# A change to a kernel

A Trainium2 kernel in Tile for eight cores. Each change is traced through the code before it is run; then its result is given, and at the end why.

## The inputs

From the reference program:

~~~python
kernel_name = 'mk_prb_d2_jaxref_r8_4d9aff'
~~~

The reference program's inputs, by name, type and shape, before any split over the cores:

~~~text
L0_attn_x: bfloat16 [4, 1024, 256]
L0_attn_w_dq: bfloat16 [256, 96]
L0_attn_g_q: bfloat16 [96]
L0_attn_w_uq: bfloat16 [96, 3072]
L0_attn_w_dkv: bfloat16 [256, 64]
L0_attn_w_kr: bfloat16 [256, 64]
L0_attn_g_kv: bfloat16 [64]
L0_attn_w_uk: bfloat16 [64, 2048]
L0_attn_w_uv: bfloat16 [64, 2048]
L0_attn_w_o: bfloat16 [2048, 256]
L0_ffn_W0: bfloat16 [1024, 256]
L0_ffn_bias0: bfloat16 [1024]
L0_ffn_W1: bfloat16 [256, 1024]
L0_ffn_bias1: bfloat16 [256]
L1_attn_W_q: bfloat16 [256, 256]
L1_attn_W_kv: bfloat16 [256, 256]
L1_attn_W_o: bfloat16 [256, 256]
L1_ffn_gate_w: bfloat16 [256, 768]
L1_ffn_up_w: bfloat16 [256, 768]
L1_ffn_down_w: bfloat16 [768, 256]
L1_ffn_gate_scale: bfloat16 [768]
L1_ffn_up_scale: bfloat16 [768]
L1_ffn_down_scale: bfloat16 [256]
~~~

## The kernel

This version passes the check below.

~~~python
import numpy as np
import ml_dtypes
import concourse.bass as bass
from concourse import mybir
F = mybir.ActivationFunctionType
A = mybir.AluOpType
AX = mybir.AxisListType
BF = mybir.dt.bfloat16
F32 = mybir.dt.float32
NPBF = ml_dtypes.bfloat16
SCALE = 192.0 ** -0.5
ET = mybir.EngineType
PACK = [[0], [1], [7, 2], [3, 6], [5, 4]]
PITCH = 704
def _offsets():
    off = {}
    for g, js in enumerate(PACK):
        o = 0
        for j in js:
            off[j] = (g, o)
            o += 512 - 64 * j
    return off
OFF = _offsets()
def input_shard_spec():
    e = ("core_a", "core_b", "hbm")
    return {
        "L0_attn_x": (("core_a", "core_b"), None, None),
        "L0_attn_w_uq": (None, e),
        "L0_attn_w_uk": (None, e),
        "L0_attn_w_uv": (None, e),
        "L0_attn_w_o": (e, None),
        "L0_ffn_W0": (e, None),
        "L0_ffn_W1": (None, e),
        "L1_ffn_gate_w": (None, e),
        "L1_ffn_up_w": (None, e),
        "L1_ffn_down_w": (None, e),
        "L1_ffn_down_scale": (e,),
    }
def _consts():
    c = {}
    c["ident"] = np.eye(128, dtype=np.float32).astype(NPBF)
    m = np.zeros((2, 128, 64), np.float32)
    for r in range(2):
        m[r] = np.arange(128)[:, None] <= 64 * r + np.arange(64)[None, :]
    d = 64
    inv = 1.0 / 10000.0 ** (np.arange(0, d, 2, dtype=np.float32) / d)
    fr = np.outer(np.arange(1024, dtype=np.float32), inv)
    cos, sin = np.cos(fr), np.sin(fr)
    rk = np.concatenate([cos, cos, -sin, sin], axis=1)
    c["ropek"] = rk.reshape(8, 128, 128).transpose(1, 0, 2).reshape(128, 1024).astype(NPBF)
    C = np.concatenate([cos, cos], axis=1).T
    S = np.concatenate([-sin, sin], axis=1).T
    tq = np.zeros((2, 128, 2, 512), np.float32)
    for r in range(2):
        pos = (np.arange(8)[:, None] * 128 + r * 64 + np.arange(64)[None, :]).reshape(-1)
        tq[r, 0:64, 0] = C[:, pos]
        tq[r, 64:128, 0] = C[:, pos]
        tq[r, 0:64, 1] = S[:, pos]
        tq[r, 64:128, 1] = S[:, pos]
    c["byr"] = np.concatenate([tq.reshape(2, 128, 1024), m], axis=2).astype(NPBF)
    n = np.arange(16)
    R = np.zeros((16, 8))
    I = np.zeros((16, 8))
    R[:, 0] = 0.25
    I[:, 0] = 0.25 * (-1.0) ** n
    for k in range(1, 8):
        R[:, k] = np.sqrt(2) / 4 * np.cos(2 * np.pi * k * n / 16)
        I[:, k] = np.sqrt(2) / 4 * np.sin(2 * np.pi * k * n / 16)
    dft = np.zeros((128, 2, 8, 8))
    for h in range(8):
        dft[16 * h:16 * h + 16, 0, h] = R
        dft[16 * h:16 * h + 16, 1, h] = I
    HR = np.zeros((16, 8))
    HI = np.zeros((16, 8))
    HX = np.zeros((16, 8))
    HR[:, 0] = 1 / 16
    HI[:, 0] = (-1.0) ** n / 16
    for k in range(1, 8):
        t = 2 * np.pi * k * n / 16
        HR[:, k] = np.cos(t) / 16
        HI[:, k] = -np.cos(t) / 16
        HX[:, k] = np.sin(t) / 16
    idft = np.zeros((128, 3, 8, 8))
    for h in range(8):
        for i, H in enumerate((HR, HI, HX)):
            idft[16 * h:16 * h + 16, i, h] = H
    ind = np.zeros((128, 4, 8), np.float32)
    for t in range(4):
        ind[:64, t, 2 * t] = 1
        ind[64:, t, 2 * t + 1] = 1
    tri = np.arange(128)[None, :] >= np.arange(128)[:, None]
    c["misc"] = np.concatenate([dft.reshape(128, 128), idft.reshape(128, 192), ind.reshape(128, 32), tri, np.kron(np.eye(16), np.ones((8, 8)))], axis=1).astype(NPBF)
    sel = np.zeros((8, 8, 8, 8, 64), np.float32)
    for p in range(8):
        r = p & 1
        for j in range(8):
            for jp in range(8):
                if jp < 2 * (j // 2):
                    sel[p, p, jp, j] = 1
                if jp < j or (jp == j and r == 1):
                    sel[p, p ^ 1, jp, j] = 1
    sel = sel.reshape(8, 8, 2, 4, 512).transpose(0, 1, 3, 2, 4).reshape(8, 32, 1024)
    c["sel"] = sel.astype(NPBF)
    return c
def kernel(tc, ins, outs):
    nc = tc.nc
    V, S_, T, G, SP = nc.vector, nc.scalar, nc.tensor, nc.gpsimd, nc.sync
    out = outs[0]
    cst = {k: nc.inline_tensor(v, name="c_" + k) for k, v in _consts().items()}
    i = lambda n: ins[n]
    pid = SP.partition_id()
    r = SP.snap(pid % 2, min_val=0, max_val=1)
    pidv = SP.snap(pid, min_val=0, max_val=7)
    rv = V.snap(V.partition_id() % 2, min_val=0, max_val=1)
    with tc.sbuf_pool(name="w", bufs=1) as w, tc.sbuf_pool(name="d", bufs=2) as dp, tc.psum_pool(name="ps", bufs=1) as ps:
        def wt(name, shape, dt=BF):
            return w.tile(shape, dt, name=name)
        def tmp(name, shape, dt=BF, bufs=2):
            return dp.tile(shape, dt, name=name, tag=name, bufs=bufs)
        def psS():
            return ps.tile([128, 2, 512], F32, name="psS", tag="S", bufs=2)
        def psO(shape):
            return ps.tile(shape, F32, name="psO", tag="O", bufs=2)
        def psM(shape=[128, 512]):
            return ps.tile(shape, F32, name="psM", tag="m", bufs=2)
        def psMb():
            return ps.tile([128, 1024], BF, name="psMb", tag="m", bufs=2)
        AW = wt("AW", [96, 8, 384])
        CW = wt("CW", [128, 8, 960])
        GU = wt("GU", [128, 4, 768])
        BS = [wt(f"BS{h}", [32, 256]) for h in range(2)]
        ALL = [wt(f"ALL{t}", [128, 8, 256]) for t in range(4)]
        msched = tc.manual_schedule(engines={ET.PE, ET.Activation, ET.DVE, ET.Pool, ET.SP})
        msched.__enter__()
        XK = wt("XK", [128, 8, 256])
        xv = i("L0_attn_x")[0].rearrange("(j p) d -> p j d", p=128)
        wuq = wt("wuq", [96, 2, 192])
        wuk = wt("wuk", [64, 256])
        ident = wt("ident", [128, 128])
        wl = wt("wl", [128, 2, 224])
        rk = wt("rk", [128, 8, 128])
        SP.dma_start(out=XK[:, 0:4], in_=xv[:, 0:4])
        SP.dma_start(out=wuq[:].rearrange("l h c -> l (h c)"), in_=i("L0_attn_w_uq")[:, :])
        SP.dma_start(out=XK[:, 4:8], in_=xv[:, 4:8])
        S_.preload_act_table_set("natural_log_exp_and_others")
        S_.dma_start(out=ident[:], in_=cst["ident"][:, :])
        SP.dma_start(out=wuk[:], in_=i("L0_attn_w_uk")[:, :])
        for a, b, n in ((64, 128, "dkv"), (0, 64, "kr"), (128, 224, "dq")):
            SP.dma_start(out=wl[:, :, a:b], in_=i("L0_attn_w_" + n).rearrange("(k p) n -> p k n", p=128))
        S_.dma_start(out=rk[:].rearrange("p j d -> p (j d)"), in_=cst["ropek"][:, :])
        rows = wt("rows", [22, 128])
        V.memset(rows[:], 0.0)
        gkv = i("L0_attn_g_kv").rearrange("(o n) -> o n", o=1)
        G.dma_start(out=rows[0:1, 0:96], in_=i("L0_attn_g_q").rearrange("(o n) -> o n", o=1))
        G.dma_start(out=rows[1:2, 0:64], in_=gkv)
        G.dma_start(out=rows[1:2, 64:128], in_=gkv)
        G.dma_start(out=rows[2:10, :], in_=i("L0_ffn_bias0").rearrange("(n p) -> n p", p=128))
        G.dma_start(out=rows[10:16, :], in_=i("L1_ffn_gate_scale").rearrange("(n p) -> n p", p=128))
        G.dma_start(out=rows[16:22, :], in_=i("L1_ffn_up_scale").rearrange("(n p) -> n p", p=128))
        byr = wt("byr", [128, 1088])
        SP.dma_start(out=byr[:], in_=cst["byr"][bass.ds(r, 1)].rearrange("o p f -> (o p) f"))
        rq = byr[:, 0:1024].rearrange("p (a f) -> p a f", a=2)
        mask = byr[:, 1024:1088]
        w0 = wt("w0", [128, 256])
        SP.dma_start(out=w0[:], in_=i("L0_ffn_W0")[:, :])
        w1 = wt("w1", [128, 2, 128])
        SP.dma_start(out=w1[:], in_=i("L0_ffn_W1").rearrange("(k p) n -> p k n", p=128))
        wuv = wt("wuv", [64, 256])
        SP.dma_start(out=wuv[:], in_=i("L0_attn_w_uv")[:, :])
        wo = wt("wo", [128, 2, 256])
        SP.dma_start(out=wo[:], in_=i("L0_attn_w_o").rearrange("(h c) n -> c h n", c=128))
        gud = wt("gud", [128, 576])
        for q, n in enumerate(("gate", "up")):
            SP.dma_start(out=gud[:, 192 * q:192 * q + 192].rearrange("p (k n) -> p k n", k=2), in_=i(f"L1_ffn_{n}_w").rearrange("(k p) n -> p k n", p=128))
        SP.dma_start(out=gud[:, 384:576].rearrange("p (k n) -> p k n", k=6), in_=i("L1_ffn_down_w").rearrange("(k p) n -> p k n", p=128))
        dsc = wt("dsc", [128, 32])
        SP.dma_start(out=dsc[:], in_=i("L1_ffn_down_scale").rearrange("(o n) -> o n", o=1).broadcast_to([128, 32]))
        misc = wt("misc", [128, 608])
        SP.dma_start(out=misc[:], in_=cst["misc"][:, :])
        Wqk = wt("Wqk", [128, 3, 2, 256])
        for a, n in enumerate(("q", "kv", "o")):
            SP.dma_start(out=Wqk[:, a], in_=i("L1_attn_W_" + n).rearrange("(k p) n -> p k n", p=128))
        XO = wt("XO", [128, 4, 256])
        xov = i("L0_attn_x")[0].rearrange("(t s two c) d -> two s c t d", s=2, two=2, c=64)
        for s in range(2):
            SP.dma_start(out=XO[64 * s:64 * s + 64], in_=xov[bass.ds(r, 1), s].rearrange("o c t d -> (o c) t d"))
        b1 = wt("b1", [128, 256])
        SP.dma_start(out=b1[:], in_=i("L0_ffn_bias1").rearrange("(o n) -> o n", o=1).broadcast_to([128, 256]))
        sel = wt("sel", [32, 2, 512])
        SP.dma_start(out=sel[:].rearrange("p a f -> p (a f)"), in_=cst["sel"][bass.ds(pidv, 1)].rearrange("o p f -> (o p) f"))
        coll = tc.collective(replica_groups=[list(range(8))], shared_outs=[AW[:], CW[:], GU[:], BS[0][:], BS[1][:]] + [a[:] for a in ALL], sems=9)
        cc = coll.__enter__()
        def share(k, dst, src, pat):
            inc = cc.remote_dma_broadcast_einops(dst, src, remote_sem=cc.sems[k], repeat=pat)
            cc.wait_inc(cc.sems[k], inc, acquire=[dst])
        P = [wt(f"P{b}", [128, 5, 2, PITCH]) for b in range(2)]
        KV = wt("KV", [128, 8, 130])
        epsl = wt("epsl", [128, 2], F32)
        V.memset(epsl[:, 0:1], 1e-5)
        V.memset(epsl[:, 1:2], 1e-6)
        ones = wt("ones", [96, 96])
        V.memset(ones[:], 1.0)
        V.memset(KV[:, :, 128:129], 1.0)
        for b in range(2):
            V.memset(P[b][:, :, :, 0:64], 0.0)
        def rsqrt(dst, src, scale, eps, shape):
            t = tmp(f"ln{shape[1]}", shape, F32)
            if eps is None:
                S_.activation(t[:], src, F.Ln, scale=scale)
            else:
                S_.activation(t[:], src, F.Ln, scale=scale, bias=epsl[:, eps:eps + 1])
            S_.activation(dst, t[:], F.Exp, scale=-0.5)
        st = wt("st", [128, 8, 6], F32)
        mv = wt("mv", [128, 8, 2], F32)
        rs = wt("rs", [128, 8], F32)
        vec = wt("vec", [128, 22], F32)
        gk1 = wt("gk1", [128, 1], F32)
        xn = wt("xn", [128, 8, 256])
        xnT = wt("xnT", [128, 2, 1024])
        xoT = wt("xoT", [128, 2, 512])
        rkk = wt("rkk", [128, 8], F32)
        ssk = wt("ssk", [128, 8], F32)
        KT = wt("KT", [128, 1024])
        mineA = wt("mineA", [96, 384])
        uT = wt("uT", [128, 320])
        qlT = wt("qlT", [96, 512])
        lats = {}
        def stats(js):
            for j in js:
                V.bn_stats(st[:, j], XK[:, j])
        def aggr(js):
            for j in js:
                V.bn_aggr(mv[:, j], st[:, j])
        def normalise(E, js):
            for j in js:
                E.tensor_scalar(xn[:, j], XK[:, j], mv[:, j, 0:1], rs[:, j:j + 1], A.subtract, A.mult)
        def transp(h):
            for k in range(2):
                pt = psMb()
                ptv = pt[:, 0:512].rearrange("p (j c) -> p j c", j=4)
                for j in range(4 * h, 4 * h + 4):
                    T.transpose(ptv[:, j - 4 * h], xn[:, j, k * 128:(k + 1) * 128], ident[:])
                S_.copy(xnT[:, k, 512 * h:512 * h + 512], pt[:, 0:512])
        def own(h):
            V.tensor_copy(xoT[:, :, 256 * h:256 * h + 256].rearrange("p k (j o c) -> p k j o c", j=4, o=1),
                          xnT[:, :, 512 * h:512 * h + 512].rearrange("p k (j two c) -> p k j two c", j=4, two=2)[:, :, :, bass.ds(rv, 1)])
        def latents(h):
            lats[h] = psS()[:, 0]
            lv = lats[h].rearrange("p (j c) -> p j c", j=4)
            for jj in range(4):
                j = 4 * h + jj
                for k in range(2):
                    T.matmul(lv[:, jj], xnT[:, k, j * 128:(j + 1) * 128], wl[:, k, 0:128], start=(k == 0), stop=(k == 1))
        def keys(h):
            lv = lats[h].rearrange("p (j c) -> p j c", j=4)
            hs = slice(4 * h, 4 * h + 4)
            sq = tmp("sqk", [128, 4, 64])
            S_.activation(sq[:], lv[:, :, 64:128], F.Square)
            t1 = tmp("t1", [128, 4, 64])
            t2 = tmp("t2", [128, 4, 64])
            V.tensor_tensor(t1[:], lv[:, :, 0:64], rk[:, hs, 0:64], A.mult)
            V.tensor_reduce(ssk[:, hs], sq[:], AX.X, A.add)
            V.tensor_tensor(t2[:, :, 0:32], lv[:, :, 32:64], rk[:, hs, 64:96], A.mult)
            V.tensor_tensor(t2[:, :, 32:64], lv[:, :, 0:32], rk[:, hs, 96:128], A.mult)
            rsqrt(rkk[:, hs], ssk[:, hs], 1.0 / 64, 1, [128, 4])
            V.tensor_tensor(KV[:, hs, 0:64], t1[:], t2[:], A.add)
            V.tensor_tensor(KV[:, hs, 64:128], lv[:, :, 64:128], rkk[:, hs].unsqueeze(2).broadcast_to([128, 4, 64]), A.mult)
        def keysT(h):
            pt = psMb()
            for jj in range(4):
                T.transpose(pt[:, jj * 128:(jj + 1) * 128], KV[:, 4 * h + jj, 0:128], ident[:])
            S_.activation(KT[:, 512 * h:512 * h + 512], pt[:, 0:512], F.Copy, scale=gk1[:])
        qls, qsqs = {}, {}
        def q_lat(h):
            qls[h] = psO([128, 512])
            for k in range(2):
                T.matmul(qls[h][0:96, 0:256], wl[:, k, 128:224], xoT[:, k, 256 * h:256 * h + 256], start=(k == 0), stop=(k == 1))
            qsqs[h] = tmp("qsq", [96, 256])
            S_.activation(qsqs[h][:], qls[h][0:96, 0:256], F.Square)
        def q_norm(h):
            qs = psM()
            T.matmul(qs[0:96, 0:256], ones[:], qsqs[h][:], start=True, stop=True)
            rqq = tmp("rqq", [96, 256], F32)
            S_.activation(rqq[:], qs[0:96, 0:256], F.Ln, scale=1.0 / 96, bias=epsl[0:96, 1:2])
            S_.activation(rqq[:], rqq[:], F.Exp, scale=-0.5)
            V.scalar_tensor_tensor(qlT[:, 256 * h:256 * h + 256], qls[h][0:96, 0:256], vec[0:96, 0:1], rqq[:], A.mult, A.mult)
        Q = wt("Q", [128, 8, 2, 512])
        oT = wt("oT", [128, 8, 512])
        rec = wt("rec", [128, 16, 4], F32)
        tt_ = {}
        def q_pe(p, c=slice(0, 512), E=None):
            t12 = tmp("t12", [128, 2, 512])
            prs = []
            for a in range(2):
                pr = psM()
                T.matmul(pr[:, 0:c.stop - c.start], AW[:, p, 128 * a:128 * a + 128], qlT[:, c], start=True, stop=True)
                prs.append(pr)
            for a in range(2):
                V.tensor_tensor(t12[:, a, c], prs[a][:, 0:c.stop - c.start], rq[:, a, c], A.mult)
            for hh in range(2):
                (E or G).tensor_tensor(Q[0:64, p, hh, c], t12[64 * hh:64 * hh + 64, 0, c], t12[64 * hh:64 * hh + 64, 1, c], A.add)
        def q_ab(p):
            ab = psM()
            T.matmul(ab[:], AW[:, p, 256:384], qlT[:], start=True, stop=True)
            S_.copy(Q[64:128, p, 0], ab[0:64])
            V.tensor_copy(Q[64:128, p, 1], ab[64:128])
        def scores(p, g):
            Pb = P[p % 2]
            js = PACK[g]
            sp = psS()
            n = 0
            for j in js:
                N = 512 - 64 * j
                for hh in range(2):
                    T.matmul(sp[:, hh, n:n + N], KT[:, j * 128:(j + 1) * 128], Q[:, p, hh, 64 * j:512], start=True, stop=True)
                n += N
            S_.activation(Pb[:, g, :, 64:64 + n], sp[:, :, 0:n], F.Exp, scale=SCALE)
            if len(js) == 1:
                v = Pb[:, g, :, 64:128]
                V.tensor_tensor(v, v, mask.unsqueeze(1).broadcast_to([128, 2, 64]), A.mult)
            else:
                d = 512 - 64 * js[0]
                v = Pb[:, g, :, 64:64 + 2 * d].rearrange("p h (b c) -> p h b c", b=2)[:, :, :, 0:64]
                V.tensor_tensor(v, v, mask.unsqueeze(1).unsqueeze(1).broadcast_to([128, 2, 2, 64]), A.mult)
        def pv(p, hh):
            Pb = P[p % 2]
            O = psO([128, 4, 65])
            for t in range(4):
                for j in range(2 * t + 2):
                    g, o = OFF[j]
                    c0 = 64 + o + 128 * t - 64 * j
                    T.matmul(O[:, t], Pb[:, g, hh, c0:c0 + 128], KV[:, j, 64:129], start=(j == 0), stop=(j == 2 * t + 1))
            if hh == 0:
                tt_[p] = tmp("ON", [128, 4, 128])
            rc = rec[:, 2 * p + hh]
            V.reciprocal(rc, O[:, :, 64])
            V.tensor_tensor(tt_[p][:, :, 64 * hh:64 * hh + 64], O[:, :, 0:64], rc.unsqueeze(2).broadcast_to([128, 4, 64]), A.mult)
        def o_T(p):
            pt = psMb()
            for t in range(4):
                T.transpose(pt[:, t * 128:(t + 1) * 128], tt_[p][:, t], ident[:])
            V.tensor_copy(oT[:, p], pt[:, 0:512])
        stats(range(4))
        aggr(range(4))
        rsqrt(rs[:, 0:4], mv[:, 0:4, 1], 1.0, 0, [128, 4])
        pa = psMb()
        for h in range(2):
            T.transpose(pa[:, h * 96:h * 96 + 96], wuq[:, h, 0:128], ident[0:96, 0:96])
            T.transpose(pa[:, 192 + h * 64:256 + h * 64], wuk[:, h * 128:h * 128 + 128], ident[0:64, 0:64])
        S_.copy(uT[:], pa[:, 0:320])
        G.tensor_copy(mineA[:, 0:128].rearrange("l (g c) -> l g c", g=2), wuq[:, :, 128:192])
        G.tensor_copy(mineA[:, 128:256].rearrange("l (g s c) -> l g s c", g=2, s=2)[:, :, 0], wuq[:, :, 160:192])
        G.tensor_copy(mineA[:, 128:256].rearrange("l (g s c) -> l g s c", g=2, s=2)[:, :, 1], wuq[:, :, 128:160])
        pw = psM()
        for h in range(2):
            T.matmul(pw[0:96, h * 64:h * 64 + 64], uT[:, h * 96:h * 96 + 96], uT[:, 192 + h * 64:256 + h * 64], start=True, stop=True)
        S_.copy(mineA[:, 256:384], pw[0:96, 0:128])
        stats([4])
        normalise(V, (0, 1))
        normalise(G, (2, 3))
        share(0, AW[:], mineA[:], "R p f -> S p R f")
        stats((5, 6, 7))
        aggr(range(4, 8))
        transp(0)
        rsqrt(rs[:, 4:8], mv[:, 4:8, 1], 1.0, 0, [128, 4])
        normalise(V, (4, 5))
        normalise(G, (6, 7))
        own(0)
        latents(0)
        q_lat(0)
        pv_ = psM()
        T.matmul(pv_[:, 0:22], rows[:], ident[0:22, 0:22], start=True, stop=True)
        V.tensor_copy(vec[:], pv_[:, 0:22])
        V.memset(gk1[0:64], 1.0)
        V.tensor_copy(gk1[64:128], vec[64:128, 1:2])
        gkf = vec[:, 1:2]
        keys(0)
        q_norm(0)
        transp(1)
        own(1)
        latents(1)
        q_lat(1)
        keysT(0)
        q_norm(1)
        q_pe(0, slice(0, 256), V)
        keys(1)
        q_pe(0, slice(256, 512), V)
        q_ab(0)
        keysT(1)
        mineC = wt("mineC", [128, 960])
        mineG = wt("mineG", [128, 384])
        wuvT = wt("wuvT", [128, 128])
        GW = wt("GW", [128, 2, 2, 2, 128])
        HW = wt("HW", [128, 3, 256])
        WoT = wt("WoT", [128, 2, 256])
        dft, idft = misc[:, 0:128], misc[:, 128:320].rearrange("p (a f) -> p a f", a=3)
        ind, tri = misc[:, 320:352].rearrange("p (t f) -> p t f", t=4), misc[:, 352:480]
        hblk = misc[:, 480:608]
        def prep_a():
            pt = psMb()
            for k in range(2):
                T.transpose(pt[:, k * 128:(k + 1) * 128], w0[:, k * 128:(k + 1) * 128], ident[:])
                T.transpose(pt[:, 256 + k * 128:384 + k * 128], w1[:, k], ident[:])
                T.transpose(pt[:, 512 + k * 64:576 + k * 64], wuv[:, k * 128:k * 128 + 128], ident[0:64, 0:64])
            V.tensor_copy(wuvT[:], pt[:, 512:640])
            V.tensor_copy(mineC[:, 0:512], pt[:, 0:512])
        def prep_b():
            po = psO([128, 512])
            for g in range(2):
                T.matmul(po[64 * g:64 * g + 64, 0:256], wuvT[:, 64 * g:64 * g + 64], wo[:, g], start=True, stop=True)
            V.tensor_scalar(mineC[:, 512:768], po[:, 0:256], gkf, None, A.mult)
        def prep_fp8():
            mt = wt("mt", [128, 576])
            V.tensor_scalar(mt[:].bitcast(mybir.dt.uint16), gud[:].bitcast(mybir.dt.uint16), 0x7F80, None, A.bitwise_and)
            V.tensor_scalar(mt[:], mt[:], 2.0 ** -6, 1.5 * 2.0 ** 20, A.max, A.mult)
            f = wt("ft", [128, 576], F32)
            G.tensor_tensor(f[:], gud[:], mt[:], A.add)
            G.tensor_tensor(mineG[:], f[:, 0:384], mt[:, 0:384], A.subtract)
            G.tensor_tensor(f[:, 384:576], f[:, 384:576], mt[:, 384:576], A.subtract)
            fd = f[:, 384:576].rearrange("p (k n) -> p k n", k=6)
            G.tensor_tensor(fd, fd, vec[:, 16:22].unsqueeze(2).broadcast_to([128, 6, 32]), A.mult)
            G.tensor_tensor(mineC[:, 768:960].rearrange("p (k n) -> p k n", k=6), fd, dsc[:].unsqueeze(1).broadcast_to([128, 6, 32]), A.mult)
        def prep_gw(ty):
            pg = psO([128, 512])
            for m in range(2):
                for k in range(2):
                    T.matmul(pg[:, (m * 2 + k) * 128:(m * 2 + k) * 128 + 128], Wqk[:, ty, k, m * 128:(m + 1) * 128], dft, start=True, stop=True)
            for m in range(2):
                V.tensor_copy(GW[:, m, ty].rearrange("p ri (k f) -> p k ri f", k=2), pg[:, m * 256:(m + 1) * 256].rearrange("p (k ri f) -> p k ri f", k=2, ri=2))
        def prep_wo():
            pt = psMb()
            for k in range(2):
                for m in range(2):
                    T.transpose(pt[:, k * 256 + m * 128:k * 256 + m * 128 + 128], Wqk[:, 2, m, k * 128:(k + 1) * 128], ident[:])
            V.tensor_copy(WoT[:].rearrange("p k n -> p (k n)"), pt[:, 0:512])
        def prep_hw(ty):
            ph = psO([128, 512])
            for k in range(2):
                T.matmul(ph[64 * k:64 * k + 64, 0:256], idft[:, ty], WoT[:, k], start=True, stop=True)
            V.tensor_copy(HW[:, ty], ph[:, 0:256])
        for p in range(8):
            scores(p, 0)
            if p < 7:
                q_pe(p + 1)
            if p == 0:
                prep_fp8()
            scores(p, 1)
            if p > 0:
                pv(p - 1, 0)
            else:
                prep_a()
            scores(p, 2)
            if p < 7:
                q_ab(p + 1)
            if p > 1:
                o_T(p - 2)
            if p == 0:
                prep_b()
            scores(p, 3)
            if p > 0:
                pv(p - 1, 1)
            else:
                prep_gw(0)
                prep_gw(1)
                share(1, CW[:], mineC[:], "R p f -> S p R f")
            scores(p, 4)
            if p == 1:
                prep_wo()
                for ty in range(3):
                    prep_hw(ty)
                share(2, GU[:].rearrange("p k (R c) -> p k R c", R=8), mineG[:].rearrange("p (k c) -> p k c", k=4), "R p k c -> S p k R c")
            if p == 2:
                G.tensor_tensor(XO[:], XO[:], b1[:].unsqueeze(1).broadcast_to([128, 4, 256]), A.add)
        DT = wt("DT", [128, 8, 512])
        def ffn0(nn):
            pd = psS()
            for e in range(2):
                for k in range(2):
                    T.matmul(pd[:, e], CW[:, 2 * nn + e, k * 128:(k + 1) * 128], xoT[:, k], start=(k == 0), stop=(k == 1))
            for e in range(2):
                n = 2 * nn + e
                S_.activation(DT[:, n], pd[:, e], F.Gelu, bias=vec[:, 2 + n:3 + n])
        o_T(6)
        ffn0(0)
        pv(7, 0)
        ffn0(1)
        pv(7, 1)
        ffn0(2)
        o_T(7)
        ffn0(3)
        S_.preload_act_table_set("natural_log_exp_and_others")
        x1 = wt("x1", [128, 4, 256], F32)
        st2 = wt("st2", [128, 4, 6], F32)
        mv2 = wt("mv2", [128, 4, 2], F32)
        rs2 = wt("rs2", [128, 4], F32)
        xn2 = wt("xn2", [128, 4, 256])
        xn2T = wt("xn2T", [128, 2, 512])
        KH = wt("KH", [128, 4, 256])
        qT = wt("qT", [128, 2, 2, 256])
        fT = wt("fT", [128, 6, 512])
        cumS = wt("cumS", [128, 2, 2, 256])
        pr = wt("pr", [128, 2, 4, 256])
        OUT = wt("OUT", [128, 4, 256])
        acc, acc2, ktm, qtm = {}, {}, {}, {}
        def e_down(h):
            acc[h] = psS()
            for n in range(8):
                for u in range(2):
                    t = 2 * h + u
                    T.matmul(acc[h][:, u, 0:256], DT[:, n, t * 128:(t + 1) * 128], CW[:, n, 256:512], start=(n == 0), stop=False)
        def proj(t):
            for p in range(8):
                T.matmul(acc[t // 2][:, t % 2, 0:256], oT[:, p, t * 128:(t + 1) * 128], CW[:, p, 512:768], start=False, stop=(p == 7))
        def resid(h):
            ts = slice(2 * h, 2 * h + 2)
            V.tensor_tensor(x1[:, ts], acc[h][:, :, 0:256], XO[:, ts], A.add)
            for t in (2 * h, 2 * h + 1):
                V.bn_stats(st2[:, t], x1[:, t])
            for t in (2 * h, 2 * h + 1):
                V.bn_aggr(mv2[:, t], st2[:, t])
            rsqrt(rs2[:, ts], mv2[:, ts, 1], 1.0, 0, [128, 2])
        def ln2(h):
            for E, t in ((V, 2 * h), (G, 2 * h + 1)):
                E.tensor_scalar(xn2[:, t], x1[:, t], mv2[:, t, 0:1], rs2[:, t:t + 1], A.subtract, A.mult)
        def ln2T(h):
            pt = psMb()
            ptv = pt[:, 0:512].rearrange("p (k u c) -> p k u c", k=2, u=2)
            for u in range(2):
                for k in range(2):
                    T.transpose(ptv[:, k, u], xn2[:, 2 * h + u, k * 128:(k + 1) * 128], ident[:])
            S_.copy(xn2T[:, :, 256 * h:256 * h + 256], pt[:, 0:512].rearrange("p (k c) -> p k c", k=2))
        def kv_mm(h):
            ktm[h] = psM([128, 2, 256])
            for u in range(2):
                for k in range(2):
                    t = 2 * h + u
                    T.matmul(ktm[h][:, u], xn2T[:, k, t * 128:(t + 1) * 128], GW[:, k, 1].rearrange("p b c -> p (b c)"), start=(k == 0), stop=(k == 1))
            sq = tmp("sq2", [128, 512])
            S_.activation(sq[:], ktm[h][:], F.Square)
            n2 = tmp("n2", [128, 32], F32)
            V.tensor_reduce(n2[:].rearrange("p (a h) -> p a h", a=2), sq[:].rearrange("p (a ri h f) -> p a h ri f", a=2, ri=2, h=16), AX.XY, A.add)
            return n2
        def kv_norm(h, n2):
            rn = tmp("rn", [128, 32], F32)
            rsqrt(rn[:], n2[:], 1.0, None, [128, 32])
            for u in range(2):
                V.tensor_tensor(KH[:, 2 * h + u].rearrange("p (ri h f) -> p ri h f", ri=2, h=16), ktm[h][:, u].rearrange("p (ri h f) -> p ri h f", ri=2, h=16),
                                rn[:, u * 16:(u + 1) * 16].unsqueeze(1).unsqueeze(3).broadcast_to([128, 2, 16, 8]), A.mult)
        def q_mm(h):
            qtm[h] = psO([128, 2, 256])
            for ri in range(2):
                for k in range(2):
                    T.matmul(qtm[h][:, ri], GW[:, k, 0, ri], xn2T[:, k, 256 * h:256 * h + 256], start=(k == 0), stop=(k == 1))
            sq = tmp("sq3", [128, 2, 256])
            S_.activation(sq[:], qtm[h][:], F.Square)
            return sq
        def q_fin(h, sq):
            pn = psM()
            for ri in range(2):
                T.matmul(pn[:, 0:256], hblk, sq[:, ri], start=(ri == 0), stop=(ri == 1))
            rh = tmp("rh", [128, 256], F32)
            S_.activation(rh[:], pn[:, 0:256], F.Ln)
            S_.activation(rh[:], rh[:], F.Exp, scale=-0.5)
            V.tensor_tensor(qT[:, h], qtm[h][:], rh[:].unsqueeze(1).broadcast_to([128, 2, 256]), A.mult)
        def sums(h):
            pb = psM()
            for t in (2 * h, 2 * h + 1):
                T.matmul(pb[0:4, 0:256], ind[:, t, 4 * h:4 * h + 4], KH[:, t], start=(t == 2 * h), stop=(t == 2 * h + 1))
            bs = wt(f"bs{h}", [4, 256])
            V.tensor_copy(bs[:], pb[0:4, 0:256])
            share(3 + h, BS[h][:], bs[:], "R p f -> S (R p) f")
        def ffn1_mm(h, nn):
            pg = psS()
            for e in range(2):
                n = 2 * nn + e
                for q in range(2):
                    for k in range(2):
                        T.matmul(pg[:, e, 256 * q:256 * q + 256], GU[:, 2 * q + k, n * 128:(n + 1) * 128], xn2T[:, k, 256 * h:256 * h + 256], start=(k == 0), stop=(k == 1))
            return pg
        def ffn1_act(h, nn, pg):
            sg = tmp("sg", [128, 2, 256])
            for e in range(2):
                n = 2 * nn + e
                S_.activation(sg[:, e], pg[:, e, 0:256], F.Silu, scale=vec[:, 10 + n:11 + n])
            V.tensor_tensor(fT[:, 2 * nn:2 * nn + 2, 256 * h:256 * h + 256], pg[:, :, 256:512], sg[:], A.mult)
        def running(h):
            cum = psM([128, 2, 256])
            for ri in range(2):
                for b in range(h + 1):
                    T.matmul(cum[:, ri], BS[b][:, ri * 128:(ri + 1) * 128], sel[:, b, 256 * h:256 * h + 256], start=(b == 0), stop=False, skip_group_check=True)
                for t in range(2):
                    T.matmul(cum[:, ri, t * 128:(t + 1) * 128], KH[:, 2 * h + t, ri * 128:(ri + 1) * 128], tri, start=False, stop=True, skip_group_check=True)
            S_.copy(cumS[:, h], cum[:])
            V.tensor_tensor(pr[:, h, 0:2], cumS[:, h], qT[:, h], A.mult)
            V.tensor_tensor(pr[:, h, 2], cumS[:, h, 1], qT[:, h, 0], A.mult)
            V.tensor_tensor(pr[:, h, 3], cumS[:, h, 0], qT[:, h, 1], A.mult)
        def down(t):
            a = psO([128, 512])[:, 0:256]
            acc2[t] = a
            for n in range(6):
                T.matmul(a.rearrange("p (R c) -> p R c", R=8), fT[:, n, t * 128:(t + 1) * 128], CW[:, :, 768 + 32 * n:800 + 32 * n], start=(n == 0), stop=False)
        ov = out.rearrange("b (t s two c) d -> t s two c b d", t=4, s=2, two=2)
        def finish(t):
            h, u = t // 2, t % 2
            for c in range(4):
                T.matmul(acc2[t], pr[:, h, c, u * 128:u * 128 + 128], HW[:, min(c, 2)], start=False, stop=(c == 3))
            V.tensor_tensor(OUT[:, t], acc2[t], x1[:, t], A.add)
            share(5 + t, ALL[t][:], OUT[:, t], "R p f -> S p R f")
        def store(t):
            av = ALL[t][:].rearrange("p (b two) d -> p two b d", two=2)
            for s in range(2):
                for two in range(2):
                    (SP if s == 0 or t < 2 else S_).dma_start(out=ov[t, s, two], in_=av[64 * s:64 * s + 64, two])
        e_down(0)
        proj(0)
        proj(1)
        resid(0)
        e_down(1)
        ln2(0)
        proj(2)
        ln2T(0)
        proj(3)
        resid(1)
        n20 = kv_mm(0)
        sq0 = q_mm(0)
        kv_norm(0, n20)
        ln2(1)
        g0 = ffn1_mm(0, 0)
        q_fin(0, sq0)
        sums(0)
        ln2T(1)
        n21 = kv_mm(1)
        sq1 = q_mm(1)
        g1 = ffn1_mm(0, 1)
        kv_norm(1, n21)
        q_fin(1, sq1)
        sums(1)
        ffn1_act(0, 0, g0)
        g2 = ffn1_mm(0, 2)
        ffn1_act(0, 1, g1)
        g3 = ffn1_mm(1, 0)
        ffn1_act(0, 2, g2)
        running(0)
        down(0)
        down(1)
        ffn1_act(1, 0, g3)
        finish(0)
        finish(1)
        g4 = ffn1_mm(1, 1)
        g5 = ffn1_mm(1, 2)
        store(0)
        ffn1_act(1, 1, g4)
        running(1)
        ffn1_act(1, 2, g5)
        store(1)
        down(2)
        down(3)
        finish(2)
        finish(3)
        store(2)
        store(3)
        msched.__exit__(None, None, None)
        coll.__exit__(None, None, None)
~~~

## The check

Each version is built for the chip and then run in the instruction-level simulator with its race detector on. The run must end, and the outputs must be finite and agree with the reference within bounds. A version can fail by a data race, a semaphore race, a deadlock, NaN or inf, wrong values, a read of memory that it has not written, or a refusal by the build. The simulator fills memory that was never written with NaN and refuses most reads of bytes that still belong to an earlier tile. Tile gives a tile its slot at its first write; tiles of one tag take their slots in the order in which the code first writes them, while other ready work may be reordered; a deadlock over slots is found when the kernel is built.

## Change 1, to the kernel above

~~~diff
--- before.py
+++ after.py
@@ -340,6 +340,65 @@
             for t in range(4):
                 T.transpose(pt[:, t * 128:(t + 1) * 128], tt_[p][:, t], ident[:])
             V.tensor_copy(oT[:, p], pt[:, 0:512])
+        one = wt("one", [128, 1], F32)
+        V.memset(one[:], 1.0)
+        def row_check():
+            ok = wt("ok", [128, 64], F32)
+            rf = rec[:].rearrange("p a t -> p (a t)")
+            V.tensor_scalar(ok[:], rf, 1e-30, None, A.is_ge)
+            V.scalar_tensor_tensor(ok[:], rf, 1e30, ok[:], A.is_le, A.mult)
+            cnt = wt("cnt", [128, 1], F32)
+            V.tensor_reduce(cnt[:], ok[:], AX.X, A.add)
+            pc = psM()
+            T.matmul(pc[0:1, 0:1], one[:], cnt[:], start=True, stop=True)
+            good = wt("good", [1, 1], mybir.dt.int32)
+            V.tensor_copy(good[:], pc[0:1, 0:1])
+            return good
+        def slow_attention():
+            MB = P[1][:].rearrange("p g h c -> p (g h c)")[:, 1024:1536].bitcast(F32)
+            V.memset(MB[0:64], 0.0)
+            V.memset(MB[64:128], 1.0)
+            pm = psM()
+            T.matmul(pm[0:64, 0:128], mask, ident[:], start=True, stop=True)
+            T.matmul(pm[64:128, 0:128], mask, ident[:], start=True, stop=True)
+            V.tensor_copy(MB[0:64, 0:128], pm[0:64, 0:128])
+            V.tensor_copy(MB[64:128, 128:256], pm[64:128, 0:128])
+            V.tensor_scalar(MB, MB, 1.0, 1e30, A.subtract, A.mult)
+            flat = [b[:].rearrange("p g h c -> p (g h c)") for b in P]
+            for p in range(8):
+                on = tmp("ON", [128, 4, 128])
+                for hh in range(2):
+                    for t in range(4):
+                        N = 256 * t + 256
+                        sp = psS()
+                        spf = sp[:].rearrange("p a f -> p (a f)")
+                        for a in range((N + 511) // 512):
+                            w_ = min(512, N - 512 * a)
+                            T.matmul(sp[:, a, 0:w_], Q[:, p, hh, 128 * t:128 * t + 128], KT[:, 512 * a:512 * a + w_], start=True, stop=True)
+                        sS = flat[0][:, 0:2048].bitcast(F32)
+                        if t:
+                            V.tensor_copy(sS[:, 0:N - 256], spf[:, 0:N - 256])
+                        V.tensor_tensor(sS[:, N - 256:N], spf[:, N - 256:N], MB, A.add)
+                        mx = tmp("mx", [128, 1], F32)
+                        V.tensor_reduce(mx[:], sS[:, 0:N], AX.X, A.max)
+                        V.tensor_scalar(mx[:], mx[:], -SCALE, None, A.mult)
+                        Pq = flat[0][:, 2048:3072]
+                        S_.activation(Pq[:, 0:N], sS[:, 0:N], F.Exp, scale=SCALE, bias=mx[:])
+                        pt = psMb()
+                        for j in range(2 * t + 2):
+                            T.transpose(pt[:, 128 * j:128 * j + 128], Pq[:, 128 * j:128 * j + 128], ident[:])
+                        PT = flat[1][:, 0:1024]
+                        S_.copy(PT[:, 0:N], pt[:, 0:N])
+                        O = psO([128, 512])
+                        for j in range(2 * t + 2):
+                            T.matmul(O[:, 0:65], PT[:, 128 * j:128 * j + 128], KV[:, j, 64:129], start=(j == 0), stop=(j == 2 * t + 1))
+                        rc = tmp("rc", [128, 1], F32)
+                        V.reciprocal(rc[:], O[:, 64:65])
+                        V.tensor_scalar(on[:, t, 64 * hh:64 * hh + 64], O[:, 0:64], rc[:], None, A.mult)
+                pt = psMb()
+                for t in range(4):
+                    T.transpose(pt[:, t * 128:(t + 1) * 128], on[:, t], ident[:])
+                V.tensor_copy(oT[:, p], pt[:, 0:512])
         stats(range(4))
         aggr(range(4))
         rsqrt(rs[:, 0:4], mv[:, 0:4, 1], 1.0, 0, [128, 4])
@@ -487,6 +546,7 @@
         pv(7, 1)
         ffn0(2)
         o_T(7)
+        good = row_check()
         ffn0(3)
         S_.preload_act_table_set("natural_log_exp_and_others")
         x1 = wt("x1", [128, 4, 256], F32)
@@ -612,6 +672,9 @@
                 for two in range(2):
                     (SP if s == 0 or t < 2 else S_).dma_start(out=ov[t, s, two], in_=av[64 * s:64 * s + 64, two])
         e_down(0)
+        gv = nc.values_load(good[0:1, 0:1], engines=[ET.PE, ET.Activation, ET.DVE], min_val=0, max_val=8192)
+        with tc.If(gv < 8192):
+            slow_attention()
         proj(0)
         proj(1)
         resid(0)
~~~

### Trace

1. Hunks in order.
 - Hunk 1a adds tile `one` [128,1] F32 and its DVE memset.
 - Hunk 1b adds `row_check`: SBUF tiles `ok`, `cnt`, `good`, one `psM` (tag "m"), an fp32 matmul.
 - Hunk 1c adds `slow_attention`: scratch inside `P[0]` and `P[1]`; tags "ON", "mx", "rc", "S", "m", "O"; it writes `oT`.
 - Hunk 2 calls `row_check()` between `o_T(7)` and `ffn0(3)`.
 - Hunk 3 loads `good` into registers on PE, Activation and DVE, then runs `slow_attention` under `tc.If(gv < 8192)`, between `e_down(0)` and `proj(0)`.

2. Who writes what `row_check` reads? `rec` is [128,16,4] F32. `pv(p, hh)` writes `rec[:, 2 * p + hh]`; p=0 gives rows 0 and 1, p=3 gives 6 and 7, p=7 gives 14 and 15. The last writer is `pv(7, 1)`, traced before the call. All 64 columns on 128 partitions are therefore written, and `one` is memset on all 128 partitions. No unwritten byte enters the count.

3. Operand legality in `row_check`. `rf` is [128,64] in SBUF, and `ok` is F32 of the same shape. The second instruction computes (rf <= 1e30) * ok in place, element on element. `cnt` is an F32 sum of at most 64 ones, so it is exact and not a low-precision accumulation. The matmul has stationary [128,1] and moving [128,1], both F32, giving `pc[0:1, 0:1]` with start and stop set. DVE copies it to int32 in SBUF; PSUM is the only PSUM input.

4. What value does `good` take? Each row sum includes at least one unmasked exponential, and the passing code multiplies by this reciprocal with a finite, correct result. A reciprocal outside [1e-30, 1e30] would need row sums near 1e30 or 1e-30, while the scores are scaled by 192**-0.5 after normalised latents. The expected count is 128*64 = 8192, an exact fp32 integer that also lies inside `min_val=0, max_val=8192`. So `gv < 8192` is false on the drawn inputs, and the fallback is built but not entered. Its numbers matter only if the count falls short.

5. Does every engine used in the block hold the register? `slow_attention` issues `V`, `T` and `S_` instructions only: memsets, tensor ops and reductions on DVE; matmuls and transposes on PE; activations and copies on Activation. There is no `G`, `SP` or DMA. The load names exactly PE, Activation and DVE. The writer of `good` is the DVE copy, and the tile's tracked access orders the register loads after it.

6. Slots across the block. `e_down(0)` holds one "S" slot (two banks) through `proj(1)` and `resid(0)`. Inside, p=0, hh=0, t=0 takes the other "S" slot. Could t=1 need the held slot? Slots come from a free pool, and `sp` is last read by the add with `MB`, inside the same trip, so the second slot is free again. The same holds at p=4 and at p=7, hh=1, t=3. Only a strict rotation would close a cycle with `proj(0)`, and allocation is from free slots.

7. Other tags. "O": `pv(7, 1)` has drained through its DVE multiply, and each trip holds one. "m": `pm` is drained by two copies; each `pt` is drained by `S_.copy` or `V.tensor_copy`. "ON": both `tt_[6]` and `tt_[7]` were read by `o_T` before. PSUM total stays 4+2+2 banks; no tag is new there.

8. Is the open accumulation group of `acc[0]` disturbed? Its matmuls used start at n=0 and left stop False. As the Trainium skill's PSUM page states, a start matmul clears bits over its own 2 KiB bank and quadrants only. Live tiles do not share banks, so the block's starts fall elsewhere, and `proj` still adds onto the partial sum.

9. Shapes in the fallback. `P[b]` flattens to 5*2*704 = 7040 bf16 elements. `MB` is elements 1024:1536 of `P[1]`, 256 F32; `PT` is 0:1024 of `P[1]`, so they do not overlap. `sS` is 0:2048 of `P[0]`, 1024 F32; `Pq` is 2048:3072. For t=0, N=256 gives one chunk; for t=2, N=768 gives chunks of 512 and 256; for t=3, N=1024 gives two of 512. `pt` holds 8*128 bf16 = 2048 bytes, one bank. Each matmul output stays within a bank.

10. Dtypes and engines there. `Pq`, `on`, `ident` and the `pt` tiles are bf16, so transposes write the input dtype. `mask` [128,64] against `ident` gives [64,128] at partitions 0 and 64. DVE adds take one PSUM input and `MB` from SBUF. The bias `mx` is [128,1] F32. `MB` gets zeros and ones before the two diagonal blocks are copied in, so even and odd query blocks see the right causal mask.

11. Are `P[0]` and `P[1]` still in use when the scratch is written? Their last readers are the matmuls of `pv(6, ...)` and `pv(7, ...)`, all traced earlier and tracked on the same tiles. Nothing later reads `P`. The writes to `oT` follow `o_T(7)` and precede `proj(0)`, which reads `oT` on PE.

12. Space in bytes per partition. Large named tiles: 184352. Large `tmp` tags: 20480. Small tiles, padded to 32: about 2784. That makes 207616. New: `one` 32, `ok` 256, `cnt` 32, `good` 32, `mx` 64, `rc` 64, total 480. The sum is 208096 against about 212,800, so it fits.

13. Activation tables: `ffn0(3)` uses Gelu, then the preload selects the exp/ln set before the branch; the fallback uses only Exp and copies. Neither outcome leaves the table wrong for `rsqrt`.

14. Weighing. No certain fault was found. How the builder treats a conditional inside a manual schedule with a collective open is not shown by any printed line. The riskiest new access is the fallback's `psS` beside the held `acc[0]`; free-pool allocation and the drain by the `MB` add close it. The branch should be skipped, and the outputs should be those of the earlier version. The forecast is a pass, with the remaining risk mostly a build refusal or a slot deadlock.

Verdict before the run: it passes the check (chance of passing: 68 in 100).

### Result

The version deadlocked.

~~~text
concourse.bass_interp.DeadlockException: Deadlock detected!
Tile psS_1298 (needed by I-1288, BassTileConditionalBlock from kernel.py::676) is waiting for a slot of tag 'S' of pool 'ps' (bufs=2); only 1 of that tag's slots is held (by psS_1259), but this control-flow block can't start until as many are free as its body uses.
If the tiles on a line above must be live at the same time, raise bufs= for their tag or give some of them another tag.
Core 0, ins I-2905, InstMatmult from kernel.py::573 deadlocked waiting for instruction I-1497, InstTensorCopy from kernel.py::401 to complete in instruction I-2905
Core 0, ins I-2905, InstMatmult from kernel.py::573 deadlocked waiting for instruction I-1288, BassTileConditionalBlock from kernel.py::676 to start in instruction I-2905
Core 0, ins I-2906, InstMatmult from kernel.py::573 deadlocked waiting for instruction I-1698, InstTensorCopy from kernel.py::401 to complete in instruction I-2906
Core 0, ins I-2906, InstMatmult from kernel.py::573 deadlocked waiting for instruction I-2905, InstMatmult from kernel.py::573 to start in instruction I-2906
Core 0, ins I-2907, InstMatmult from kernel.py::573 deadlocked waiting for instruction I-2906, InstMatmult from kernel.py::573 to start in instruction I-2907
Core 0, ins I-2909, InstMatmult from kernel.py::573 deadlocked waiting for instructio
~~~

## Trying a fix

The message says that the conditional block I-1288, `with tc.If(gv < 8192):` at line 676, cannot start: its body's `psS_1298` lacks a slot of tag 'S' (bufs=2), because `psS_1259` holds one. By position the holder is `acc[0]`, which `e_down(0)` opened just above the block. It is released only after `resid(0)` has read it, and that read needs `proj(0)` and `proj(1)`. The matmul I-2905 at line 573, inside `proj`, waits for the block and for its copy into `oT`, I-1497 at line 401. This closes the cycle. The block needs as many slots free as its body uses before it starts. A repair must leave no 'S' tile live across it. PSUM has no spare bank, so `e_down(0)` moves below the block. The printed message is cut at its end.

~~~diff
--- before.py
+++ after.py
@@ -672,8 +672,8 @@
                 for two in range(2):
                     (SP if s == 0 or t < 2 else S_).dma_start(out=ov[t, s, two], in_=av[64 * s:64 * s + 64, two])
-        e_down(0)
         gv = nc.values_load(good[0:1, 0:1], engines=[ET.PE, ET.Activation, ET.DVE], min_val=0, max_val=8192)
         with tc.If(gv < 8192):
             slow_attention()
+        e_down(0)
         proj(0)
         proj(1)
~~~

At the block, the 'S' tiles of `ffn0(3)` have been read by its activations, and the 'm', 'O' and "ON" tiles traced earlier have their last readers before it. Both 'S' slots can therefore be free, while `acc[0]` opens afterwards and keeps its order of accumulation. No space is added. The remaining risk is a second fault in the conditional itself, such as its register loads or its place inside the manual schedule and collective, which the deadlock may have hidden. Chance of passing: 82 in 100.

The patched version passed the check.

The run confirms that the block gets its slots once `e_down(0)` follows it; the branch's own numbers are not shown, and the patched version was not run on a chip. The patch cures the fault and keeps the whole change, but gives up issuing the matmuls of `e_down(0)` ahead of the branch. "A repair must leave no 'S' tile live across it" is too strong: one `sp = psS()` above the body's loops would need one slot, free beside `acc[0]`.

## Why change 1 failed

The deciding rule comes from the message: a control-flow block "can't start until as many are free as its body uses". The body calls `sp = psS()` in every trip, so its tiles may rotate through both slots. Before the change no block stood between `acc[h] = psS()` and `resid(0)`; a later "S" tile could take the other slot once it was free, or that of `acc[0]` once `resid(0)` had read it.

On a chip. The build stops while the instructions are being ordered, so no program exists and nothing reaches a chip.

The trace in hindsight. Step 6 had the right pair, `acc[0]` and the body's `sp`, and closed it wrongly with "Only a strict rotation would close a cycle with `proj(0)`, and allocation is from free slots". It assumed that the body of a `tc.If` needs a free slot only trip by trip, at each tile's first write, as outside a branch, and missed that the block can't start until as many are free as its body uses. The sign to look for was `sp = psS()` inside the loop, with `bufs=2` and a slot held across `with tc.If(gv < 8192):`: a demand of two against one free.

Step 4 expects a count of 8192. No run printed it, and it could not decide the case: a branch not taken still needs its slots when instructions are ordered. Step 14 repeats the false closure in its forecast. Step 7 names no slot of "m" or "O" held across the branch; the patched version agrees, as its body still uses those tags. The byte total in step 12 does not bear on the fault.

To carry over. When a control-flow block such as `tc.If` is put between the first write and the last read of a pool tile, count the slots of that tag that the whole body uses and add those held across the branch. With a tile that the body itself uses counted only once, the sum must fit `bufs`, whether or not the branch is expected to be taken.
